# A change to a kernel

A Trainium2 kernel in raw Bass. Each change is traced through the code before it is run; then its result is given, and at the end why.

## The inputs

The reference program's inputs, by name, type and shape:

~~~text
x: float32 [64, 64, 128]
ctx_1024: float32 [64, 64, 128]
g_xattn: float32 [1]
g_ffn: float32 [1]
L0_xattn_ln1_g: float32 [128]
L0_xattn_ln1_b: float32 [128]
L0_xattn_ln2_g: float32 [128]
L0_xattn_ln2_b: float32 [128]
L0_xattn_Wq: float32 [128, 128]
L0_xattn_Wk: float32 [128, 128]
L0_xattn_Wv: float32 [128, 128]
L0_xattn_Wfc: float32 [128, 128]
L0_ffn_Wg: float32 [128, 8]
L0_ffn_Ws1: float32 [128, 256]
L0_ffn_Ws3: float32 [128, 256]
L0_ffn_Ws2: float32 [256, 128]
L0_ffn_We1: float32 [8, 128, 256]
L0_ffn_We3: float32 [8, 128, 256]
L0_ffn_We2: float32 [8, 256, 128]
~~~

## The kernel

This version passes the check below. Parts that the changes do not touch are left out, as marked.

~~~python
from contextlib import ExitStack
import concourse.bass as bass
from concourse import mybir
ALU = mybir.AluOpType
ACT = mybir.ActivationFunctionType
AX_X = mybir.AxisListType.X
F32 = mybir.dt.float32
F32R = mybir.dt.float32r
P = 128
EPS = 1e-5
def gated_attention_and_experts(nc, x, ctx_in, g_xattn, g_ffn, ln1_g, ln1_b, ln2_g, ln2_b,
                                wq, wk, wv, wfc, wg, ws1, ws3, ws2, we1, we3, we2, out, w_dram):
    B, L, D = x.shape
    E, _, F = we1.shape
    HEADS = 16
    HD = D // HEADS
    SCALE = float(HD) ** -0.5
    NT = B * L // P
    HG = HEADS // 2
    CG = HG * HD
    NE = E + 1
    FH = F // P
    CH = 4
    NC = NT // CH
    CT = CH * P
# ... lines 26 to 35 stand in the diff
    with ExitStack() as stack:
        def sb(name, shape, dt=F32):
            return stack.enter_context(nc.sbuf_tensor(name, shape, dt))
        def sem(name):
            return stack.enter_context(nc.semaphore(name))
        x_sb = sb("x_sb", [P, NT, D])
        c_sb = sb("c_sb", [P, NT, D])
        w_raw = sb("w_raw", [P, WALL])
        w_hi = sb("w_hi", [P, WALL], F32R)
        w_lo = sb("w_lo", [P, WALL], F32R)
        xT_hi = sb("xT_hi", [P, NC, CT], F32R)
        xT_lo = sb("xT_lo", [P, NC, CT], F32R)
        wq_sb = sb("wq_sb", [P, D])
        wk_sb = sb("wk_sb", [P, D])
# ... lines 50 to 57 stand in the diff
        gate3 = sb("gate3", [P, 1])
        ident = sb("ident", [P, P])
        head_ab = sb("head_ab", [P, 2, HG])
# ... lines 61 to 70 left out
        norm = sb("norm", [P, 2, 2, D])
        sT = sb("sT", [P, 2, D])
        tT = sb("tT", [P, 2, D])
        k_st = sb("k_st", [P, 2, 2, L])
        k_mask = sb("k_mask", [P, 2, 2, HG, L])
        q_blk = sb("q_blk", [P, 2, 2, P])
# ... lines 77 to 79 left out
        probT = sb("probT", [P, 2, NHP, P])
        inv_sum = sb("inv_sum", [P, NHP, 2])
        attn = sb("attn", [P, 2, D])
        attnT = sb("attnT", [P, 2, D])
        stats2 = sb("stats2", [P, 6])
        mv2 = sb("mv2", [P, 2, 2])
        xT_f32 = sb("xT_f32", [P, 2, D])
        xn2 = sb("xn2", [P, 2, D])
        order = sb("order", [P, E])
        top1 = sb("top1", [P, NT])
        top2 = sb("top2", [P, NT])
        rank = sb("rank", [P, NT])
        share = sb("share", [P, NT])
        wgt = sb("wgt", [P, NT, E])
        wb = [t[:, 0:CH * E * P].rearrange("p (k e q) -> p k e q", k=CH, e=E)
              for t in (w_raw, c_sb[:, :, :].rearrange("p t d -> p (t d)"))]
# ... lines 96 to 118 stand in the diff
        small_in = sem("small_in")
        w_all_in = sem("w_all_in")
        out_done = sem("out_done")
        ident_zero = sem("ident_zero")
        consts_ready = sem("consts_ready")
        mask_step = sem("mask_step")
        mask_ready = sem("mask_ready")
        v_static = sem("v_static")
        gate_ready = sem("gate_ready")
# ... lines 128 to 131 left out
        scale_ready = sem("scale_ready")
        var2_done = sem("var2_done")
        tail_step = sem("tail_step")
# ... lines 135 to 141 stand in the diff
        k_masked = sem("k_masked")
        s_ready = sem("s_ready")
        max_done = sem("max_done")
# ... lines 145 to 150 left out
        attn_ready = sem("attn_ready")
        attn_turned = sem("attn_turned")
        attnT_ready = sem("attnT_ready")
        fc_ready = sem("fc_ready")
        x2_ready = sem("x2_ready")
        stats2_done = sem("stats2_done")
        aggr2_done = sem("aggr2_done")
        xT_f32_ready = sem("xT_f32_ready")
        xn2_ready = sem("xn2_ready")
        xn2_turned = sem("xn2_turned")
        xT_hi_ready = sem("xT_hi_ready")
# ... lines 162 to 169 stand in the diff
        g_ready = sem("g_ready")
        u_ready = sem("u_ready")
        silu_done = sem("silu_done")
# ... lines 173 to 176 left out
        wgt_ready = sem("wgt_ready")
        wgt_turned = sem("wgt_turned")
        wgtT_ready = sem("wgtT_ready")
        wgt_stored = sem("wgt_stored")
        wb_first = sem("wb_first")
        wb_in = [sem("wb_even_in"), sem("wb_odd_in")]
        uw_done = sem("uw_done")
        yT_ready = sem("yT_ready")
# ... lines 185 to 191 stand in the diff
            for t in range(FIRST, LOOP_FROM):
                step(t, t % 2)
            with eng.Fori(0, (LOOP_TO - LOOP_FROM) // 2) as j:
                for u in range(2):
                    step(j * 2 + (LOOP_FROM + u), (LOOP_FROM + u) % 2)
            for t in range(LOOP_TO, LAST + 1):
                step(t, t % 2)
        def within(i):
            return not isinstance(i, int) or 0 <= i < NT
        def reused(i, n=2):
            return not isinstance(i, int) or i >= n
        UNITS = 2 * NE
        def expert_units(eng, first, unit):
            first()
            for n in range(UNITS):
                unit(0, n, True)
            with eng.Fori(1, NC // 2 - 1) as j:
                for n in range(UNITS):
                    unit(j, n, True)
            for n in range(UNITS):
                unit(NC // 2 - 1, n, n < UNITS - 1)
# ... lines 213 to 216 left out
        def chunk_before(j, n, slot):
            if n % NE != slot or (isinstance(j, int) and j == 0 and n == slot):
                return None
            return chunk_of(j, n) - 1
        def w_up(w, e, which, f):
            at = e * UP + which * F + f * P
            return w[:, at:at + P]
        def w_down(w, e, f):
            at = WUP + (e * FH + f) * D
            return w[:, at:at + D]
# ... lines 227 to 242 stand in the diff
            sp.dma_start(up[:, 0:E, 1, :], we3.rearrange("e d f -> d e f")).then_inc(w_all_in, 16)
            sp.dma_start(up[:, E, 0, :], ws1).then_inc(w_all_in, 16)
# ... lines 245 to 258 stand in the diff
                    if c == 0:
                        sp.dma_start(wb[0][:, :, 0:2, :], src[:, 0:2, :].partition_broadcast(P)).then_inc(wb_first, 16)
                        sp.dma_start(wb[0][:, :, 2:E, :], src[:, 2:E, :].partition_broadcast(P)).then_inc(wb_in[0], 16)
                    else:
                        sp.dma_start(wb[c % 2], src.partition_broadcast(P)).then_inc(wb_in[c % 2], 16)
                if c >= 2:
                    o = slice((c - 2) * CH, (c - 1) * CH)
                    sp.wait_ge(result_ready, c - 1)
                    sp.dma_start(ot[:, o, :], x_sb[:, o, :]).then_inc(out_done, 16)
            sp.wait_ge(out_done, 16 * NC)
        @block.gpsimd
        def _(pool):
            pool.memset(ident[:, :], 0.0).then_inc(ident_zero, 1)
            pool.memset(head_ab[:, :, :], 1.0).then_inc(mask_step, 1)
            pool.wait_ge(ident_zero, 1)
            pool.affine_select(out=ident[:, :], in_=ident[:, :], compare_op=ALU.not_equal, fill=1.0, base=0,
                               pattern=[[-1, P]], channel_multiplier=1).then_inc(consts_ready, 1)
            pool.wait_ge(mask_step, 1)
            pool.affine_select(out=head_ab[:, :, :], in_=head_ab[:, :, :], compare_op=ALU.is_ge, fill=0.0, base=0,
                               pattern=[[-CG, 2], [-HD, HG]], channel_multiplier=1).then_inc(mask_step, 1)
            pool.wait_ge(mask_step, 2)
            pool.affine_select(out=head_ab[:, :, :], in_=head_ab[:, :, :], compare_op=ALU.is_ge, fill=0.0,
                               base=HD - 1, pattern=[[CG, 2], [HD, HG]], channel_multiplier=-1).then_inc(mask_step, 1)
            pool.wait_ge(mask_step, 3)
            pool.tensor_tensor(head_mask[:, :], head_ab[:, 0, :], head_ab[:, 1, :], ALU.add).then_inc(mask_ready, 1)
# ... lines 284 to 286 left out
            i.then_inc(consts_ready, 1)
# ... lines 288 to 291 left out
            def step(t, b):
# ... lines 293 to 295 left out
                if within(i):
# ... lines 297 to 301 left out
                    pool.tensor_tensor(var_eps[:, :], mv[:, b, :, 1], eps[:, :], ALU.add).then_inc(scale_step, 1)
# ... lines 303 to 306 left out
                    pool.tensor_tensor(var_x[:, :], mv[:, b, 1, 1:2], one, ALU.mult).then_inc(scale_step, 1)
                    pool.wait_ge(scale_step, at + 3)
                    pool.tensor_tensor(var_x[:, :], var_x[:, :], one, ALU.mult).then_inc(scale_step, 1)
                    pool.wait_ge(scale_step, at + 4)
                    pool.tensor_tensor(var_b_eps[:, 0:1], var_x[:, :], eps[:, 0:1], ALU.add).then_inc(scale_step, 1)
                if within(i2):
                    pool.wait_ge(aggr2_done, i2 + 1)
                    pool.tensor_tensor(var_b_eps[:, 1:2], mv2[:, b, 1:2], eps[:, 0:1], ALU.add).then_inc(var2_done, 1)
                    pool.wait_ge(var2_done, i2 + 1)
                if within(i):
# ... lines 317 to 323 left out
                    pool.tensor_tensor(one, rstd_b[:, b, 0:1], one, ALU.mult).then_inc(scale_ready, 1)
                    pool.wait_ge(scale_ready, i + 1)
                elif within(i2):
# ... lines 327 to 330 left out
                    pool.wait_ge(tail_step, i2 - (NT - 6) + 1)
                i = t + 1
                if within(i):
                    pool.wait_ge(k_out, i + 1)
                    if reused(i):
                        pool.wait_ge(s_ready, i - 1)
                    shape = [P, 2, HG, L]
                    pool.tensor_tensor(k_mask[:, m, :, :, :],
                                       k_st[:, m, :, :].unsqueeze(2).broadcast_to(shape),
                                       head_mask[:, :].unsqueeze(1).unsqueeze(3).broadcast_to(shape),
                                       ALU.mult).then_inc(k_masked, 1)
                i = t - 5
                if within(i):
# ... lines 344 to 351 stand in the diff
            attention_steps(pool, step)
            def low(j, n, f):
# ... lines 354 to 356 left out
                pool.tensor_tensor(h_lo[:, m, f, :], h[:, f, :], h_hi[:, m, f, :].bitcast(F32),
                                   ALU.subtract).then_inc(h_lo_done, 1)
            def unit(j, n, more):
# ... lines 360 to 362 left out
            expert_units(pool, lambda: [low(0, 0, f) for f in range(FH)], unit)
        @block.scalar
        def _(act):
            for t, src in ((wq_sb, wq), (wk_sb, wk), (wv_sb, wv), (wfc_sb, wfc)):
                act.dma_start(t[:, :], src).then_inc(w_in, 16)
            for k, src in enumerate((ln1_g, ln1_b, ln2_g, ln2_b)):
                act.dma_start(ln_sb[:, k:k + 1], src.rearrange("(d a) -> d a", a=1)).then_inc(small_in, 16)
            for k, src in enumerate((g_xattn, g_ffn)):
                act.dma_start(gate_raw[:, k:k + 1], src.partition_broadcast(P)).then_inc(small_in, 16)
# ... lines 372 to 377 stand in the diff
                if within(i):
                    act.wait_ge(s_shifted, i + 1)
                    act.activation(prob[:, m, :, :], prob[:, m, :, :], ACT.Exp, scale=SCALE).then_inc(exp_done, 1)
                if within(t):
                    if isinstance(t, int) and t == 0:
                        act.wait_ge(v_static, 2)
                    if reused(t):
                        act.wait_ge(o_ready, t - 1)
                    for s in range(2):
                        r = slice(L * s, L * s + L)
                        last = act.activation(v_mov[r, b, :, :, HD * s:HD * s + HD],
                                              p_v[r, :, :, :].rearrange("p a h d -> p h a d"), ACT.Copy)
                    last.then_inc(v_out, 1)
                i = t + 1
# ... lines 392 to 420 stand in the diff
                        act.wait_ge(prob_turned, i * 2 + half + 1)
                        if reused(i) and half == 0:
# ... lines 423 to 446 stand in the diff
                    act.wait_ge(g_ready, u * FH + f + 1)
                    act.activation(ps[:, 2 * f, :], ps[:, 2 * f, :], ACT.Silu).then_inc(silu_done, 1)
            def high(j, n):
                u = j * UNITS + n
                m = n % 2
                for f in range(FH):
                    act.wait_ge(h_done, u * FH + f + 1)
                    if not (isinstance(j, int) and j == 0 and n < 2):
                        act.wait_ge(y_ready, u - 1)
                    act.activation(h_hi[:, m, f, :], h[:, f, :], ACT.Copy).then_inc(h_hi_done, 1)
            def unit(j, n, more):
# ... lines 458 to 463 stand in the diff
            def take_sums(c, m):
                act.wait_ge(y_ready, c * NE + NE)
                if not (isinstance(c, int) and c == 0):
                    act.wait_ge(y_turned, c)
                act.activation(yT, ps[:, 4 + m, :], ACT.Copy).then_inc(yT_ready, 1)
# ... lines 469 to 471 left out
            expert_units(act, first, unit)
            take_sums(NC - 1, 1)
        @block.vector
        def _(dve):
            dve.memset(q_blk[:, :, :, :], 0.0)
            dve.memset(v_mov[:, :, :, :, :], 0.0).then_inc(v_static, 1)
# ... lines 478 to 483 stand in the diff
                    if reused(t + 3, 1):
                        dve.wait_ge(aggr_done, t + 3)
# ... lines 486 to 499 stand in the diff
                        dve.wait_ge(prob_turned, (t - 1) * 2)
                    dve.tensor_reduce(row_max[:, b, :], p_s, AX_X, ALU.max).then_inc(max_done, 1)
# ... lines 502 to 521 stand in the diff
                    dve.bn_stats(stats[:, 1, :], x_sb[:, i, :]).then_inc(stats_done, 1)
                i = t + 2
                if within(i):
                    dve.wait_ge(scale_ready, i + 1)
                    if reused(i):
                        dve.wait_ge(norm_turned, i - 1)
                    dve.tensor_scalar(norm[:, b, 0, :], c_sb[:, i, :], mv[:, b, 0, 0:1], scale_in[:, b, 0:1],
                                      ALU.subtract, ALU.mult)
                    dve.tensor_scalar(norm[:, b, 1, :], x_sb[:, i, :], mv[:, b, 1, 0:1], scale_in[:, b, 1:2],
                                      ALU.subtract, ALU.mult).then_inc(norm_ready, 1)
                i = t - 4
                if within(i):
                    if within(t + 2):
                        dve.wait_ge(scale_ready, t + 3)
                    else:
                        dve.wait_ge(tail_step, i - (NT - 6) + 1)
                    if reused(i):
# ... lines 539 to 544 stand in the diff
                        dve.wait_ge(xn2_ready, t - 4)
                if within(t + 3):
                    dve.wait_ge(stats_done, t + 4)
                i = t - 1
                if within(i):
                    dve.wait_ge(o_ready, i + 1)
                    for s in range(2):
                        r = slice(L * s, L * s + L)
                        last = dve.reciprocal(inv_sum[r, :, :], p_o[r, :, s, 2 * HD:VW])
                    last.then_inc(inv_done, 1)
                if within(t - 3):
                    dve.bn_aggr(mv2[:, m, :], stats2[:, :]).then_inc(aggr2_done, 1)
# ... lines 557 to 559 left out
                if within(i):
                    dve.wait_ge(inv_done, i + 1)
                    if reused(i):
                        dve.wait_ge(attn_turned, i - 1)
                    for s in range(2):
                        r = slice(L * s, L * s + L)
                        last = dve.tensor_tensor(
                            attn[r, m, :].rearrange("p (h s d) -> p h s d", s=2, d=HD),
# ... lines 568 to 608 stand in the diff
                m = (n // NE) % 2
                first = isinstance(j, int) and j == 0
                for f in range(FH):
# ... lines 612 to 623 left out
                    if e == E:
                        dve.tensor_scalar(uw[:, f, :], ps[:, 2 * f + 1, :], gate3[:, 0:1], None,
                                          ALU.mult).then_inc(uw_done, 1)
                    else:
                        dve.tensor_tensor(uw[:, f, :].rearrange("p (k q) -> p k q", k=CH),
                                          ps[:, 2 * f + 1, :].rearrange("p (k q) -> p k q", k=CH),
                                          wb[m][:, :, e, :], ALU.mult).then_inc(uw_done, 1)
                for f in range(FH):
# ... lines 632 to 635 left out
                    dve.tensor_tensor(h[:, f, :], ps[:, 2 * f, :], uw[:, f, :], ALU.mult).then_inc(h_done, 1)
            def add_sums(c):
                o = slice(c * CH, (c + 1) * CH) if isinstance(c, int) else bass.ts(c, CH)
                dve.wait_ge(y_turned, c + 1)
                dve.tensor_tensor(x_sb[:, o, :], ps[:, 6, :].rearrange("p (k d) -> p k d", k=CH), x_sb[:, o, :],
                                  ALU.add).then_inc(result_ready, 1)
# ... lines 642 to 647 stand in the diff
            expert_units(dve, lambda: hidden(0, 0), unit)
            add_sums(NC - 1)
        @block.tensor
# ... lines 651 to 656 stand in the diff
                if within(i):
                    pe.wait_ge(norm_ready, i + 1)
                    if reused(i, 1):
                        pe.wait_ge(sT_ready, i)
                    if within(t - 6):
                        pe.wait_ge(xT_f32_ready, t - 5)
                    pe.transpose(p_in[:, 0, :], norm[:, m, 0, :], ident[:, :])
                    pe.transpose(p_in[:, 1, :], norm[:, m, 1, :], ident[:, :]).then_inc(norm_turned, 1)
                if within(t):
                    pe.wait_ge(q_out, t + 1)
                    pe.wait_ge(k_masked, t + 1)
                    if reused(t, 1):
                        pe.wait_ge(s_shifted, t)
                    for g in range(2):
# ... lines 671 to 697 stand in the diff
                    pe.wait_ge(exp_done, i + 1)
                    flat = prob[:, m, :, :].rearrange("p h k -> p (h k)")
                    for half in range(2):
                        if reused(i, 1):
                            pe.wait_ge(probT_done, i * 2 - 1 + half)
                        for hp in range(half * NHP // 2, (half + 1) * NHP // 2):
# ... lines 704 to 712 stand in the diff
                    pe.wait_ge(xn2_ready, i + 1)
                    if not within(t + 1) and reused(i, 1):
                        pe.wait_ge(xT_f32_ready, i)
                    pe.transpose(p_x2, xn2[:, m, :], ident[:, :]).then_inc(xn2_turned, 1)
                i = t - 1
                if within(i):
                    pe.wait_ge(v_out, i + 1)
                    pe.wait_ge(probT_done, i * 2 + 2)
                    if reused(i, 1):
                        pe.wait_ge(attn_ready, i)
                    for hp in range(NHP):
                        last = pe.matmul(p_o[:, hp, :, :].rearrange("p b v -> p (b v)"), probT[:, m, hp, :],
# ... lines 725 to 744 stand in the diff
                e = expert_of(n)
                first = isinstance(j, int) and j == 0
                for f in range(FH):
                    for which, done, free in ((1, u_ready, uw_done), (0, g_ready, h_done)):
                        if not (first and n == 0):
                            pe.wait_ge(free, (u - 1) * FH + f + 1)
                        o = ps[:, 2 * f + which, :]
                        pe.matmul(o, w_up(w_hi, e, which, f), xT_hi[:, c, :], start=True, stop=False)
                        pe.matmul(o, w_up(w_hi, e, which, f), xT_lo[:, c, :], start=False, stop=False)
                        pe.matmul(o, w_up(w_lo, e, which, f), xT_hi[:, c, :], start=False, stop=True).then_inc(done, 1)
            def unit(j, n, more):
                if more:
                    up(j, n + 1)
# ... lines 758 to 760 left out
                first = isinstance(j, int) and j == 0
                for f in range(FH):
                    pe.wait_ge(h_lo_done, u * FH + f + 1)
                    if f == 0 and e == E and not (first and n <= NE):
                        pe.wait_ge(yT_ready, chunk_of(j, n) - 1)
                    o = ps[:, 4 + n // NE, :]
                    head = e == E and f == 0
                    tail = e == E - 1 and f == FH - 1
                    hi = h_hi[:, m, f, :]
                    pe.matmul(o, w_down(w_hi, e, f), hi, start=head, stop=False)
# ... lines 771 to 776 stand in the diff
            def turn_sums(c):
                pe.wait_ge(yT_ready, c + 1)
                if not (isinstance(c, int) and c == 0):
                    pe.wait_ge(result_ready, c)
# ... lines 781 to 794 stand in the diff
        'L0_ffn_Ws2', 'L0_ffn_We1', 'L0_ffn_We3', 'L0_ffn_We2']
_OUTS = [((64, 64, 128), 'float32')]
def kernel(**inputs):
# ... lines 798 to 807 left out
    for i, (shape, dtype) in enumerate(_OUTS):
# ... lines 809 to 815 left out
~~~

## The check

Each version is built for the chip and then run in the instruction-level simulator with its race detector on. The run must end, and the outputs must be finite and agree with the reference within bounds. A version can fail by a data race, a semaphore race, a deadlock, NaN or inf, wrong values, a read of memory that it has not written, or a refusal by the build. The simulator fills memory that was never written with NaN and refuses most reads of bytes that still belong to an earlier tile.

## Change 1, to the kernel above

~~~diff
--- before.py
+++ after.py
@@ -26,10 +26,13 @@
     UP = 2 * F
     WUP = NE * UP
     WALL = WUP + NE * FH * D
-    WSL = WALL // NT
+    WSL = 2 * P
+    SPLITS = WALL // WSL
+    WS_FROM = NT - SPLITS
+    HT = NT // 2
     VW = 2 * HD + 2
     NHP = HEADS // 2
-    assert B % 2 == 0 and L == 64 and D == P and WALL % NT == 0 and NC % 2 == 0
+    assert B % 2 == 0 and L == 64 and D == P and WALL % WSL == 0 and 0 < WS_FROM < 6 and HT * E == P and NC % 2 == 0
     xt = x.rearrange("(t b) l d -> (b l) t d", b=2)
     ct = ctx_in.rearrange("(t b) l d -> (b l) t d", b=2)
     ot = out.rearrange("(t b) l d -> (b l) t d", b=2)
@@ -50,8 +53,6 @@
         wv_sb = sb("wv_sb", [P, D])
         wfc_sb = sb("wfc_sb", [P, D])
         wg_raw = sb("wg_raw", [P, E])
-        wg_hi = sb("wg_hi", [P, E], F32R)
-        wg_lo = sb("wg_lo", [P, E], F32R)
         ln_sb = sb("ln_sb", [P, 4])
         gate_raw = sb("gate_raw", [P, 2])
         gate = sb("gate", [P, 2])
@@ -96,23 +97,26 @@
         prob_flat = prob[:, :, :, :].rearrange("p b h k -> p (b h k)")
         h = prob_flat[:, 0:FH * CT].rearrange("p (f q) -> p f q", f=FH)
         uw = prob_flat[:, FH * CT:2 * FH * CT].rearrange("p (f q) -> p f q", f=FH)
-        gt, gt2, pick1, pick2, key = (
-            probT[:, k // NHP, k % NHP:k % NHP + 2, :].rearrange("p a (t e) -> p (a t) e", e=E)
-            for k in range(0, 10, 2))
-        wgtT = probT[:, 1, 4:6, :]
         yT = k_mask[:, 0, :, :, :].rearrange("p a h k -> p (a h k)")[:, 0:CT]
         h_hi = sb("h_hi", [P, 2, FH, CT], F32R)
         h_lo = sb("h_lo", [P, 2, FH, CT], F32R)
+        def routing_place(half, k):
+            return c_sb[:, k, :] if half == 0 else probT[:, 0, k, :]
+        def by_tile(v):
+            return v.rearrange("p (t e) -> p t e", e=E)
+        WGT_T = 5
         ps = stack.enter_context(nc.psum_tensor("ps", [P, 8, 512], F32))
         p_in = ps[:, 0, 0:2 * D].rearrange("p (a d) -> p a d", a=2)
         p_x2 = ps[:, 0, 2 * D:3 * D]
-        p_kq = ps[:, 1, 0:4 * L].rearrange("p (a l) -> p a l", a=4)
+        p_q = ps[:, 1, 0:2 * L].rearrange("p (a l) -> p a l", a=2)
         p_v = ps[:, 1, 256:256 + 2 * CG].rearrange("p (a h d) -> p a h d", a=2, d=HD)
         p_s = ps[:, 2:4, :].rearrange("p g (h k) -> p (g h) k", k=L)
         p_pT = ps[:, 4:6, :]
         p_o = ps[:, 6, 0:NHP * 2 * VW].rearrange("p (h b v) -> p h b v", h=NHP, b=2)
         p_out = ps[:, 7, 0:D]
-        p_wT = ps[:, 7, 0:2 * P].rearrange("p (a q) -> p a q", a=2)
+        p_k = ps[:, 7, D:D + 2 * L].rearrange("p (a l) -> p a l", a=2)
+        p_wT = ps[:, 7, D:D + P]
+        p_logit = ps[:, 7, 2 * D:2 * D + NT * E].rearrange("p (t e) -> p t e", e=E)
         x_in = [sem(f"x_in{i}") for i in range(4)]
         c_in = [sem(f"c_in{i}") for i in range(4)]
         w_in = sem("w_in")
@@ -135,7 +139,8 @@
         norm_ready = sem("norm_ready")
         norm_turned = sem("norm_turned")
         sT_ready = sem("sT_ready")
-        kqv_ready = sem("kqv_ready")
+        k_ready = sem("k_ready")
+        qv_ready = sem("qv_ready")
         k_out = sem("k_out")
         q_out = sem("q_out")
         v_out = sem("v_out")
@@ -162,8 +167,6 @@
         xT_lo_ready = sem("xT_lo_ready")
         w_hi_ready = sem("w_hi_ready")
         w_split = sem("w_split")
-        wg_hi_ready = sem("wg_hi_ready")
-        wg_split = sem("wg_split")
         logits_ready = sem("logits_ready")
         gate_exp = sem("gate_exp")
         route = sem("route")
@@ -185,7 +188,7 @@
         y_turned = sem("y_turned")
         result_ready = sem("result_ready")
         block = stack.enter_context(nc.Block())
-        FIRST, LAST = -3, NT + 4
+        FIRST, LAST = -3, NT + 5
         LOOP_FROM = 6
         LOOP_TO = LOOP_FROM + 2 * ((NT - 3 - LOOP_FROM) // 2)
         def attention_steps(eng, step):
@@ -227,16 +230,26 @@
         def xT_tile(t, i):
             flat = t[:, :, :].rearrange("p c t -> p (c t)")
             return flat[:, i * P:(i + 1) * P] if isinstance(i, int) else flat[:, bass.ts(i, P)]
+        def splits(t):
+            return not isinstance(t, int) or WS_FROM <= t < NT
         def w_slice(t):
+            t = t - WS_FROM
             return slice(t * WSL, (t + 1) * WSL) if isinstance(t, int) else bass.ts(t, WSL)
+        ROUTE_PARTS = 5
+        EXP_STEP = NT - 4
+        ROUTE_STEP = NT - 3
+        TURN_STEP = NT + 1
+        ROUTE_SLOT = 1
+        TURN_SLOT = 7
+        IN_FROM = [0, 4, LOOP_FROM + 2, 20]
         @block.sync
         def _(sp):
-            q = NT // 4
-            sp.dma_start(c_sb[:, 0:q, :], ct[:, 0:q, :]).then_inc(c_in[0], 16)
-            sp.dma_start(x_sb[:, 0:q, :], xt[:, 0:q, :]).then_inc(x_in[0], 16)
-            for k in range(1, 4):
-                sp.dma_start(c_sb[:, k * q:(k + 1) * q, :], ct[:, k * q:(k + 1) * q, :]).then_inc(c_in[k], 16)
-                sp.dma_start(x_sb[:, k * q:(k + 1) * q, :], xt[:, k * q:(k + 1) * q, :]).then_inc(x_in[k], 16)
+            for k, (i0, i1) in enumerate(zip(IN_FROM, IN_FROM[1:] + [NT])):
+                sp.dma_start(c_sb[:, i0:i1, :], ct[:, i0:i1, :]).then_inc(c_in[k], 16)
+                sp.dma_start(x_sb[:, i0:i1, :], xt[:, i0:i1, :]).then_inc(x_in[k], 16)
+                if k == 0:
+                    sp.wait_ge(small_in, 16 * 7)
+                    sp.wait_ge(w_in, 64)
             up = w_raw[:, 0:WUP].rearrange("p (e w f) -> p e w f", e=NE, w=2)
             down = w_raw[:, WUP:WALL].rearrange("p (e d) -> p e d", e=NE * FH)
             sp.dma_start(up[:, 0:E, 0, :], we1.rearrange("e d f -> d e f")).then_inc(w_all_in, 16)
@@ -245,14 +258,18 @@
             sp.dma_start(up[:, E, 1, :], ws3).then_inc(w_all_in, 16)
             sp.dma_start(down[:, 0:E * FH, :], we2.rearrange("e (h f) d -> f (e h) d", f=P)).then_inc(w_all_in, 16)
             sp.dma_start(down[:, E * FH:NE * FH, :], ws2.rearrange("(h f) d -> f h d", f=P)).then_inc(w_all_in, 16)
-            sp.wait_ge(wgtT_ready, 1)
-            for half in range(2):
-                rows = w_dram[half * NT // 2:(half + 1) * NT // 2, :, :].rearrange("t e q -> (t e) q")
-                sp.dma_start(rows, wgtT[:, half, :]).then_inc(wgt_stored, 16)
-            sp.wait_ge(wgt_stored, 32)
-            sp.wait_ge(w_split, NT)
+            def store_weights(half):
+                sp.wait_ge(wgtT_ready, half + 1)
+                rows = w_dram[half * HT:(half + 1) * HT, :, :].rearrange("t e q -> (t e) q")
+                sp.dma_start(rows, routing_place(half, WGT_T)).then_inc(wgt_stored, 16)
+            store_weights(0)
+            sp.wait_ge(w_split, SPLITS)
             for c in range(NC + 2):
                 if c < NC:
+                    if c == 2:
+                        store_weights(1)
+                    if c in (0, NC // 2):
+                        sp.wait_ge(wgt_stored, 16 if c == 0 else 32)
                     if c >= 2:
                         sp.wait_ge(uw_done, FH * NE * (c - 1))
                     src = w_dram[c * CH:(c + 1) * CH, :, :]
@@ -344,8 +361,8 @@
                     pool.wait_ge(xT_f32_ready, i + 1)
                     pool.tensor_tensor(xT_tile(xT_lo, i), xT_f32[:, m, :], xT_tile(xT_hi, i).bitcast(F32),
                                        ALU.subtract).then_inc(xT_lo_ready, 1)
-                if within(t):
-                    pool.wait_ge(w_hi_ready, t + 1)
+                if splits(t):
+                    pool.wait_ge(w_hi_ready, t - WS_FROM + 1)
                     s = w_slice(t)
                     pool.tensor_tensor(w_lo[:, s], w_raw[:, s], w_hi[:, s].bitcast(F32),
                                        ALU.subtract).then_inc(w_split, 1)
@@ -372,6 +389,12 @@
             act.dma_start(wg_raw[:, :], wg).then_inc(small_in, 16)
             act.wait_ge(small_in, 16 * 7)
             act.activation(gate[:, :], gate_raw[:, :], ACT.Tanh).then_inc(gate_ready, 1)
+            def gate_exponentials(half):
+                act.activation(by_tile(routing_place(half, 0)), p_logit[:, half * HT:(half + 1) * HT, :], ACT.Exp,
+                               scale=-1.0).then_inc(gate_exp, 1)
+            def take_weights(half):
+                act.wait_ge(wgt_turned, half + 1)
+                act.activation(routing_place(half, WGT_T), p_wT, ACT.Copy).then_inc(wgtT_ready, 1)
             def step(t, b):
                 m = 1 - b
                 i = t - 1
@@ -392,29 +415,28 @@
                 if within(i):
                     act.wait_ge(norm_turned, i + 1)
                     if reused(i):
-                        act.wait_ge(kqv_ready, i - 1)
+                        act.wait_ge(qv_ready, i - 1)
                     act.activation(sT[:, m, :], p_in[:, 0, :], ACT.Identity, bias=ln_sb[:, 1:2], scale=ln_sb[:, 0:1])
                     act.activation(tT[:, m, :], p_in[:, 1, :], ACT.Identity, bias=ln_sb[:, 3:4],
                                    scale=ln_sb[:, 2:3]).then_inc(sT_ready, 1)
+                if within(t + 1):
+                    act.wait_ge(k_ready, t + 2)
+                if within(t - 2):
+                    act.wait_ge(attn_turned, t - 1)
+                if isinstance(t, int) and t == EXP_STEP:
+                    gate_exponentials(0)
+                if isinstance(t, int) and t == TURN_STEP:
+                    take_weights(0)
+                i = t + 1
+                if within(i):
+                    if reused(i):
+                        act.wait_ge(k_masked, i - 1)
+                    act.activation(k_st[:, m, :, :], p_k, ACT.Copy).then_inc(k_out, 1)
                 i = t - 2
                 if within(i):
-                    act.wait_ge(attn_turned, i + 1)
                     if reused(i):
                         act.wait_ge(fc_ready, i - 1)
                     act.activation(attnT[:, b, :], p_out, ACT.Copy).then_inc(attnT_ready, 1)
-                i = t + 1
-                if within(i):
-                    act.wait_ge(kqv_ready, i + 1)
-                    if reused(i):
-                        act.wait_ge(k_masked, i - 1)
-                        act.wait_ge(s_ready, i - 1)
-                    act.activation(k_st[:, m, :, :], p_kq[:, 0:2, :], ACT.Copy).then_inc(k_out, 1)
-                    if isinstance(i, int) and i == 0:
-                        act.wait_ge(v_static, 1)
-                    for s in range(2):
-                        r = slice(L * s, L * s + L)
-                        last = act.activation(q_blk[r, m, :, r], p_kq[r, 2:4, :], ACT.Copy)
-                    last.then_inc(q_out, 1)
                 i = t - 1
                 if within(i):
                     for half in range(2):
@@ -423,24 +445,33 @@
                             act.wait_ge(o_ready, i - 1)
                         act.activation(probT[:, m, half * NHP // 2:(half + 1) * NHP // 2, :].rearrange("p h q -> p (h q)"),
                                        p_pT[:, half, :], ACT.Copy).then_inc(probT_done, 1)
+                i = t + 1
+                if within(i):
+                    act.wait_ge(qv_ready, i + 1)
+                    if reused(i):
+                        act.wait_ge(s_ready, i - 1)
+                    if isinstance(i, int) and i == 0:
+                        act.wait_ge(v_static, 1)
+                    for s in range(2):
+                        r = slice(L * s, L * s + L)
+                        last = act.activation(q_blk[r, m, :, r], p_q[r, :, :], ACT.Copy)
+                    last.then_inc(q_out, 1)
                 i = t - 5
                 if within(i):
                     act.wait_ge(xn2_turned, i + 1)
                     act.activation(xT_tile(xT_hi, i), p_x2, ACT.Copy)
                     if reused(i):
                         act.wait_ge(xT_lo_ready, i - 1)
+                        act.wait_ge(logits_ready, i - 1)
                     act.activation(xT_f32[:, m, :], p_x2, ACT.Copy).then_inc(xT_f32_ready, 1)
-                if within(t):
-                    if isinstance(t, int) and t == 0:
+                if splits(t):
+                    if isinstance(t, int) and t == WS_FROM:
                         act.wait_ge(w_all_in, 96)
                     s = w_slice(t)
                     act.activation(w_hi[:, s], w_raw[:, s], ACT.Copy).then_inc(w_hi_ready, 1)
             attention_steps(act, step)
-            act.wait_ge(logits_ready, 1)
-            act.activation(gt[:, :, :], ps[:, 6, 0:NT * E].rearrange("p (t e) -> p t e", e=E), ACT.Exp,
-                           scale=-1.0).then_inc(gate_exp, 1)
-            act.wait_ge(wgt_turned, 1)
-            act.activation(wgtT, p_wT, ACT.Copy).then_inc(wgtT_ready, 1)
+            act.wait_ge(logits_ready, NT)
+            gate_exponentials(1)
             def silu(j, n):
                 u = j * UNITS + n
                 for f in range(FH):
@@ -458,6 +489,8 @@
                 if more:
                     silu(j, n + 1)
                     high(j, n + 1)
+                if isinstance(j, int) and (j, n) == (0, TURN_SLOT):
+                    take_weights(1)
                 c = chunk_before(j, n, 1)
                 if c is not None:
                     take_sums(c, (n // NE + 1) % 2)
@@ -478,6 +511,47 @@
             dve.wait_ge(v_static, 1)
             dve.memset(v_mov[0:L, :, :, :, 2 * HD:2 * HD + 1], 1.0)
             dve.memset(v_mov[L:P, :, :, :, 2 * HD + 1:2 * HD + 2], 1.0).then_inc(v_static, 1)
+            count = [0]
+            def then(instruction):
+                count[0] += 1
+                instruction.then_inc(route, 1)
+                dve.wait_ge(route, count[0])
+            full = [P, HT, E]
+            def spread(v):
+                return v.unsqueeze(2).broadcast_to(full)
+            def routing(half, part):
+                tiles = slice(half * HT, (half + 1) * HT)
+                gt, gt2, pick1, pick2, key = (by_tile(routing_place(half, k)) for k in range(5))
+                late = order[:, :].unsqueeze(1).broadcast_to(full)
+                def pick(scores, top, picked):
+                    then(dve.tensor_tensor(key, scores, spread(top), ALU.is_equal))
+                    then(dve.tensor_tensor(key, key, late, ALU.mult))
+                    then(dve.tensor_reduce(rank[:, tiles], key, AX_X, ALU.max))
+                    then(dve.tensor_tensor(picked, key, spread(rank[:, tiles]), ALU.is_equal))
+                if part == 0:
+                    if half == 0:
+                        then(dve.tensor_scalar(gate3[:, :], gate[:, 1:2], 1.0 / 3.0, None, ALU.mult))
+                    dve.wait_ge(gate_exp, half + 1)
+                    then(dve.tensor_scalar(gt, gt, 1.0, None, ALU.add))
+                    then(dve.reciprocal(gt, gt))
+                    then(dve.tensor_reduce(top1[:, tiles], gt, AX_X, ALU.max))
+                if part == 1:
+                    dve.wait_ge(consts_ready, 2)
+                    pick(gt, top1[:, tiles], pick1)
+                if part == 2:
+                    then(dve.scalar_tensor_tensor(out=gt2, in0=pick1, scalar=-4.0, in1=gt, op0=ALU.mult, op1=ALU.add))
+                    then(dve.tensor_reduce(top2[:, tiles], gt2, AX_X, ALU.max))
+                    then(dve.tensor_tensor(share[:, tiles], top1[:, tiles], top2[:, tiles], ALU.add))
+                    then(dve.reciprocal(share[:, tiles], share[:, tiles]))
+                if part == 3:
+                    pick(gt2, top2[:, tiles], pick2)
+                if part == 4:
+                    then(dve.tensor_scalar(share[:, tiles], share[:, tiles], gate3[:, 0:1], None, ALU.mult))
+                    then(dve.tensor_tensor(top1[:, tiles], top1[:, tiles], share[:, tiles], ALU.mult))
+                    then(dve.tensor_tensor(top2[:, tiles], top2[:, tiles], share[:, tiles], ALU.mult))
+                    then(dve.tensor_tensor(pick1, pick1, spread(top1[:, tiles]), ALU.mult))
+                    then(dve.tensor_tensor(pick2, pick2, spread(top2[:, tiles]), ALU.mult))
+                    dve.tensor_tensor(wgt[:, tiles, :], pick1, pick2, ALU.add).then_inc(wgt_ready, 1)
             def step(t, b):
                 m = 1 - b
                 if within(t + 3):
@@ -486,14 +560,6 @@
                     if reused(t + 3):
                         dve.wait_ge(norm_ready, t + 2)
                 i = t - 3
-                if within(i):
-                    if reused(i, 1):
-                        dve.wait_ge(aggr2_done, i)
-                    dve.wait_ge(fc_ready, i + 1)
-                    if isinstance(i, int) and i == 0:
-                        dve.wait_ge(gate_ready, 1)
-                    dve.scalar_tensor_tensor(out=x_sb[:, i, :], in0=p_out, scalar=gate[:, 0:1], in1=x_sb[:, i, :],
-                                             op0=ALU.mult, op1=ALU.add).then_inc(x2_ready, 1)
                 if within(t):
                     dve.wait_ge(s_ready, t + 1)
                     if reused(t):
@@ -502,20 +568,20 @@
                     dve.wait_ge(max_done, t + 1)
                     if within(i):
                         dve.wait_ge(x2_ready, i + 1)
+                        if reused(i, 1):
+                            dve.wait_ge(aggr2_done, i)
                     dve.tensor_tensor(prob[:, b, :, :], p_s,
                                       row_max[:, b, :].unsqueeze(2).broadcast_to([P, HEADS, L]),
                                       ALU.subtract).then_inc(s_shifted, 1)
                 elif within(i):
                     dve.wait_ge(x2_ready, i + 1)
+                    dve.wait_ge(aggr2_done, i)
                 if within(i):
                     dve.bn_stats(stats2[:, :], x_sb[:, i, :]).then_inc(stats2_done, 1)
                 i = t + 3
                 if within(i):
-                    if isinstance(i, int) and i == 0:
-                        dve.wait_ge(c_in[0], 16)
-                        dve.wait_ge(x_in[0], 16)
-                    if isinstance(i, int) and i == LOOP_FROM + 2:
-                        for k in range(1, 4):
+                    for k in range(4):
+                        if isinstance(i, int) and i == min(IN_FROM[k], LOOP_FROM + 2):
                             dve.wait_ge(c_in[k], 16)
                             dve.wait_ge(x_in[k], 16)
                     dve.bn_stats(stats[:, 0, :], c_sb[:, i, :])
@@ -539,6 +605,13 @@
                         dve.wait_ge(xn2_turned, i - 1)
                     dve.tensor_scalar(xn2[:, b, :], x_sb[:, i, :], mv2[:, b, 0:1], rstd_b[:, b, 1:2], ALU.subtract,
                                       ALU.mult).then_inc(xn2_ready, 1)
+                i = t - 2
+                if within(i):
+                    dve.wait_ge(fc_ready, i + 1)
+                    if isinstance(i, int) and i == 0:
+                        dve.wait_ge(gate_ready, 1)
+                    dve.scalar_tensor_tensor(out=x_sb[:, i, :], in0=p_out, scalar=gate[:, 0:1], in1=x_sb[:, i, :],
+                                             op0=ALU.mult, op1=ALU.add).then_inc(x2_ready, 1)
                 if within(t - 3):
                     dve.wait_ge(stats2_done, t - 2)
                     if reused(t - 3):
@@ -568,41 +641,11 @@
                             p_o[r, :, s, 0:2 * HD].rearrange("p h (s d) -> p h s d", s=2),
                             inv_sum[r, :, :].unsqueeze(3).broadcast_to([L, NHP, 2, HD]), ALU.mult)
                     last.then_inc(attn_ready, 1)
+                if isinstance(t, int) and 0 <= t - ROUTE_STEP < ROUTE_PARTS - 1:
+                    routing(0, t - ROUTE_STEP)
+                if isinstance(t, int) and t == TURN_STEP - 1:
+                    routing(0, ROUTE_PARTS - 1)
             attention_steps(dve, step)
-            dve.tensor_copy(wg_hi[:, :], wg_raw[:, :]).then_inc(wg_hi_ready, 1)
-            dve.wait_ge(wg_hi_ready, 1)
-            dve.tensor_tensor(wg_lo[:, :], wg_raw[:, :], wg_hi[:, :].bitcast(F32), ALU.subtract).then_inc(wg_split, 1)
-            count = [0]
-            def then(instruction):
-                count[0] += 1
-                instruction.then_inc(route, 1)
-                dve.wait_ge(route, count[0])
-            full = [P, NT, E]
-            def spread(v):
-                return v[:, :].unsqueeze(2).broadcast_to(full)
-            then(dve.tensor_scalar(gate3[:, :], gate[:, 1:2], 1.0 / 3.0, None, ALU.mult))
-            dve.wait_ge(gate_exp, 1)
-            then(dve.tensor_scalar(gt[:, :, :], gt[:, :, :], 1.0, None, ALU.add))
-            then(dve.reciprocal(gt[:, :, :], gt[:, :, :]))
-            late = order[:, :].unsqueeze(1).broadcast_to(full)
-            dve.wait_ge(consts_ready, 2)
-            for scores, top, pick in ((gt, top1, pick1), (gt2, top2, pick2)):
-                then(dve.tensor_reduce(top[:, :], scores[:, :, :], AX_X, ALU.max))
-                then(dve.tensor_tensor(key[:, :, :], scores[:, :, :], spread(top), ALU.is_equal))
-                then(dve.tensor_tensor(key[:, :, :], key[:, :, :], late, ALU.mult))
-                then(dve.tensor_reduce(rank[:, :], key[:, :, :], AX_X, ALU.max))
-                then(dve.tensor_tensor(pick[:, :, :], key[:, :, :], spread(rank), ALU.is_equal))
-                if pick is pick1:
-                    then(dve.scalar_tensor_tensor(out=gt2[:, :, :], in0=pick[:, :, :], scalar=-4.0, in1=gt[:, :, :],
-                                                  op0=ALU.mult, op1=ALU.add))
-            then(dve.tensor_tensor(share[:, :], top1[:, :], top2[:, :], ALU.add))
-            then(dve.reciprocal(share[:, :], share[:, :]))
-            then(dve.tensor_scalar(share[:, :], share[:, :], gate3[:, 0:1], None, ALU.mult))
-            then(dve.tensor_tensor(top1[:, :], top1[:, :], share[:, :], ALU.mult))
-            then(dve.tensor_tensor(top2[:, :], top2[:, :], share[:, :], ALU.mult))
-            then(dve.tensor_tensor(pick1[:, :, :], pick1[:, :, :], spread(top1), ALU.mult))
-            then(dve.tensor_tensor(pick2[:, :, :], pick2[:, :, :], spread(top2), ALU.mult))
-            dve.tensor_tensor(wgt[:, :, :], pick1[:, :, :], pick2[:, :, :], ALU.add).then_inc(wgt_ready, 1)
             def hidden(j, n):
                 u = j * UNITS + n
                 e = expert_of(n)
@@ -642,6 +685,8 @@
             def unit(j, n, more):
                 if more:
                     hidden(j, n + 1)
+                if isinstance(j, int) and j == 0 and 0 <= n - ROUTE_SLOT < ROUTE_PARTS:
+                    routing(1, n - ROUTE_SLOT)
                 c = chunk_before(j, n, 2)
                 if c is not None:
                     add_sums(c)
@@ -651,6 +696,10 @@
         def _(pe):
             pe.wait_ge(consts_ready, 1)
             pe.wait_ge(w_in, 64)
+            def turn_weights(half):
+                pe.wait_ge(wgt_ready, half + 1)
+                flat = wgt[:, half * HT:(half + 1) * HT, :].rearrange("p t e -> p (t e)")
+                pe.transpose(p_wT, flat, ident[:, :]).then_inc(wgt_turned, 1)
             def step(t, b):
                 m = 1 - b
                 i = t + 1
@@ -671,27 +720,28 @@
                         last = pe.matmul(ps[:, 2 + g, :], q_blk[:, b, g, :],
                                          k_mask[:, b, g, :, :].rearrange("p h k -> p (h k)"), start=True, stop=True)
                     last.then_inc(s_ready, 1)
+                if within(t - 3) or within(t - 6):
+                    pe.wait_ge(x2_ready, min(t - 2, NT) if isinstance(t, int) else t - 2)
+                i = t - 6
+                if within(i):
+                    pe.wait_ge(xT_f32_ready, i + 1)
+                    pe.matmul(p_logit[:, i, :], xT_f32[:, b, :], wg_raw[:, :], start=True,
+                              stop=True).then_inc(logits_ready, 1)
                 i = t + 1
                 if within(i):
                     pe.wait_ge(sT_ready, i + 1)
                     if reused(i, 1):
-                        pe.wait_ge(v_out, i)
-                    for which, w, src in ((0, wk_sb, sT), (1, wq_sb, tT)):
-                        for g in range(2):
-                            for s in range(2):
-                                pe.matmul(p_kq[L * s:L * s + L, 2 * which + g, :], w[:, g * CG:(g + 1) * CG],
-                                          src[:, m, L * s:L * s + L], start=True, stop=True)
-                    for s in range(2):
-                        for o in range(2):
-                            last = pe.matmul(p_v[L * o:L * o + L, s, :, :], sT[:, m, L * s:L * s + L],
-                                             wv_sb[:, :].rearrange("p (h o d) -> p o h d", o=2, d=HD)[:, o, :, :],
-                                             start=True, stop=True)
-                    last.then_inc(kqv_ready, 1)
+                        pe.wait_ge(k_out, i)
+                    for g in range(2):
+                        for s in range(2):
+                            last = pe.matmul(p_k[L * s:L * s + L, g, :], wk_sb[:, g * CG:(g + 1) * CG],
+                                             sT[:, m, L * s:L * s + L], start=True, stop=True)
+                    last.then_inc(k_ready, 1)
+                if isinstance(t, int) and t == TURN_STEP:
+                    turn_weights(0)
                 i = t - 2
                 if within(i):
                     pe.wait_ge(attn_ready, i + 1)
-                    if reused(i, 1):
-                        pe.wait_ge(x2_ready, i)
                     pe.transpose(p_out, attn[:, b, :], ident[:, :]).then_inc(attn_turned, 1)
                 i = t - 1
                 if within(i):
@@ -704,9 +754,25 @@
                             last = pe.transpose(ps[:, 4 + half, (hp % 4) * P:(hp % 4 + 1) * P],
                                                 flat[:, hp * P:(hp + 1) * P], ident[:, :])
                         last.then_inc(prob_turned, 1)
+                i = t + 1
+                if within(i):
+                    if reused(i, 1):
+                        pe.wait_ge(v_out, i)
+                    for g in range(2):
+                        for s in range(2):
+                            pe.matmul(p_q[L * s:L * s + L, g, :], wq_sb[:, g * CG:(g + 1) * CG],
+                                      tT[:, m, L * s:L * s + L], start=True, stop=True)
+                    for s in range(2):
+                        for o in range(2):
+                            last = pe.matmul(p_v[L * o:L * o + L, s, :, :], sT[:, m, L * s:L * s + L],
+                                             wv_sb[:, :].rearrange("p (h o d) -> p o h d", o=2, d=HD)[:, o, :, :],
+                                             start=True, stop=True)
+                    last.then_inc(qv_ready, 1)
                 i = t - 2
                 if within(i):
                     pe.wait_ge(attnT_ready, i + 1)
+                    if within(t + 1):
+                        pe.wait_ge(k_out, t + 2)
                     pe.matmul(p_out, attnT[:, b, :], wfc_sb[:, :], start=True, stop=True).then_inc(fc_ready, 1)
                 i = t - 5
                 if within(i):
@@ -725,20 +791,10 @@
                                          v_mov[:, m, hp, :, :].rearrange("p b v -> p (b v)"), start=True, stop=True)
                     last.then_inc(o_ready, 1)
             attention_steps(pe, step)
+            pe.wait_ge(w_split, SPLITS)
             pe.wait_ge(xT_lo_ready, NT)
-            pe.wait_ge(wg_split, 1)
-            pe.wait_ge(attn_ready, NT)
-            for i in range(NT):
-                o = ps[:, 6, i * E:(i + 1) * E]
-                pe.matmul(o, xT_tile(xT_hi, i), wg_hi[:, :], start=True, stop=False)
-                pe.matmul(o, xT_tile(xT_lo, i), wg_hi[:, :], start=False, stop=False)
-                last = pe.matmul(o, xT_tile(xT_hi, i), wg_lo[:, :], start=False, stop=True)
-            last.then_inc(logits_ready, 1)
-            pe.wait_ge(w_split, NT)
             pe.wait_ge(s_shifted, NT)
-            pe.wait_ge(gate_exp, 1)
             pe.wait_ge(probT_done, 2 * NT)
-            pe.wait_ge(x2_ready, NT)
             def up(j, n):
                 u = j * UNITS + n
                 c = chunk_of(j, n)
@@ -771,6 +827,9 @@
                     pe.matmul(o, w_down(w_lo, e, f), hi, start=False, stop=False)
                     last = pe.matmul(o, w_down(w_hi, e, f), h_lo[:, m, f, :], start=False, stop=tail)
                 last.then_inc(y_ready, 1)
+                if isinstance(j, int) and (j, n) == (0, TURN_SLOT):
+                    pe.wait_ge(gate_exp, 2)
+                    turn_weights(1)
                 c = chunk_before(j, n, 2)
                 if c is not None:
                     turn_sums(c)
@@ -781,14 +840,7 @@
                 for k in range(CH):
                     last = pe.transpose(ps[:, 6, k * P:(k + 1) * P], yT[:, k * P:(k + 1) * P], ident[:, :])
                 last.then_inc(y_turned, 1)
-            def first_unit():
-                up(0, 0)
-                pe.wait_ge(wgt_ready, 1)
-                flat = wgt[:, :, :].rearrange("p t e -> p (t e)")
-                for half in range(2):
-                    last = pe.transpose(p_wT[:, half, :], flat[:, half * P:(half + 1) * P], ident[:, :])
-                last.then_inc(wgt_turned, 1)
-            expert_units(pe, first_unit, unit)
+            expert_units(pe, lambda: up(0, 0), unit)
             turn_sums(NC - 1)
 _INS = ['x', 'ctx_1024', 'g_xattn', 'g_ffn', 'L0_xattn_ln1_g', 'L0_xattn_ln1_b', 'L0_xattn_ln2_g', 'L0_xattn_ln2_b',
         'L0_xattn_Wq', 'L0_xattn_Wk', 'L0_xattn_Wv', 'L0_xattn_Wfc', 'L0_ffn_Wg', 'L0_ffn_Ws1', 'L0_ffn_Ws3',
~~~

### Trace

1. The hunks, in order.
 - Constants: WSL, SPLITS, WS_FROM, HT and the assert.
 - `wg_hi`/`wg_lo` dropped.
 - Routing scratch moves to `routing_place`: `c_sb[:, k, :]` for half 0, `probT[:, 0, k, :]` for half 1.
 - PSUM: `p_q` stays in bank 1; `p_k` and `p_logit` join `p_out` and `p_wT` in bank 7.
 - `kqv_ready` becomes `k_ready` and `qv_ready`; the wg semaphores go.
 - LAST = NT+5; split and routing step constants; new input DMA chunks; `store_weights` by half.
 - Pool and ACT: splits shifted, k/q copies separated, exponentials and weight copies by half.
 - DVE: `routing` in parts, the x2 update moved to i = t-2, post-loop routing removed.
 - PE: logits per tile in fp32, k and qv separated, `turn_weights`, post-loop waits trimmed.

2. Constants. x is 64x64x128, so NT=32. HT*E==P gives E=8, NE=9. `up` fills banks 2f+which below bank 4, so FH=2, F=256. WUP=4608, WALL=6912, WSL=256, SPLITS=27, WS_FROM=5; the assert holds. LOOP_TO=6+2*11=28, LAST=37. Splits run at t=5..31, giving slices 0..26, and `w_hi_ready` is awaited as t-4, which is 1..27. The `w_all_in` wait sits at t=5, which is unrolled. Closed.

3. Inputs. IN_FROM=[0,4,8,20]. DVE waits chunk 0 at i=0, chunk 1 at i=4 (t=1), chunks 2 and 3 at i=8 (t=5). Every first read is covered. SP's wait on `small_in` 112 counts 4+2+1 ACT DMAs, and ACT issues them with nothing in front but other DMAs. No hang.

4. Does anything in bank 7 collide? PE in step t: wait `x2_ready` t-2, logits(t-6), k(t+1) after `k_out`, attn transpose(t-2), then fc(t-2) after `attnT_ready` and `k_out` t+2. ACT waits `k_ready` t+2 and `attn_turned` t-1 before either bank-7 copy. So at t=10, ACT reads only after k(11) and transpose(8), and PE touches banks 4, 5 and 1 until both copies have signalled. DVE reads `p_out` after `fc_ready`, and the next step's PE wait `min(t-2, NT)` covers it: t=3 waits 1, t=34 waits 32. At t=2 no earlier x2 exists. The Trainium skill states collisions per bank and quadrant, reads included; ACT's reads precede fc and DVE's follow it, so those two readers are also apart.

5. The special bank-7 reads. At t=28 `gate_exponentials(0)` precedes the k copy on ACT; that copy's `k_out` 30 gates fc. It needs logits 0..15, written by t=21, and ACT's wait on `k_ready` 30 is later on PE. At t=33 `turn_weights(0)` runs before the attn transpose of tile 31; ACT waits `attn_turned` 32 and `wgt_turned` 1, reads, then copies attnT, whose signal gates fc. At t=33, x2_ready 31 has protected the write. `p_k` was last read at t=30. Half 1: logits 31 at t=37, ACT waits 32, PE waits `gate_exp` 2 before `turn_weights(1)`. Expert work uses banks 0-6 only. Does start=True erase old logits? It clears bits, not data, and no logit accumulates.

6. Deadlock in the moved x2. DVE step t now waits `fc_ready` t-1 before aggr2(t-3). PE's fc(t-2) needs attnT(t-2), k_out(t+1), probs(t-1). ACT's sT(t+1) needs `norm_turned` from norm(t+1), DVE step t-1. exp(t-1) needs DVE step t-1. k_st(t+1) needs `k_masked` t, tile t-1, from Pool step t-2. s(t) needs k_masked tile t, Pool step t-1. Part of Pool's i and i2 assignment is left out; the printed tail constant and aggr2 indices fit i2=t-3, so Pool step t-1 needs aggr2 from DVE step t-1. `v_out` t+1 comes early in ACT step t. No edge returns to the rest of DVE step t. stats2(t-3) reads x2 from step t-1, and `aggr2_done` is waited on in both branches.

7. Bank 1 and q/v. q(t+1) waits `v_out` t+1, and `q_out` t+1 was awaited by s(t) earlier in the step. ACT copies q after `qv_ready`; `sT`/`tT` reuse waits `qv_ready` i-1, later on PE than k. Closed.

8. Logits. `xT_f32` tile i is written in slot 1-b at t=i+5, which is i%2, and read in slot b at t=i+6, also i%2. The overwrite waits `logits_ready` i-1, met by PE step t-1. `wg_raw` arrived before ACT's 112 wait, and `xT_f32_ready` carries that to PE. The operands are both F32, moving 8 columns inside one bank.

9. Routing on DVE. Parts 0..3 run at t=29..32, part 4 also at t=32; half 1 runs at units 1..5. All are unrolled, so `count` matches issue order, and each `then` waits for its result. `c_sb` tiles 0..5 were normalised by t=3. Half 1 uses `probT` slot 0, last read for tile 30 at t=31; `logits_ready` 32 is later on PE. gate3 is written in half 0, ahead of any expert use.

10. Does wb overwrite live scratch? wb[1] spans all 4096 columns of `c_sb`, including the half-0 weight row. SP waits `wgt_stored` 16 before c=0, hence before c=1; that store depends on the finished half-0 routing. wb[0] overlays `w_raw`, and `w_split` 27 precedes it. c=4 waits 32 before reading the second half. Rows of the two stores are disjoint from chunks 0..3. The 16 wait precedes issue of the second store, so counts do not mix.

11. Unit order. ACT's `take_weights(1)` at unit 7 needs PE's turn at unit 7, which needs `h_lo` of unit 7 (Pool unit 6, behind ACT unit 6) and `wgt_ready` 2 (DVE unit 5). ACT's high(8) before it needs y of unit 6. SP's c=2 then proceeds; chunks 0 and 1 are already loaded. No cycle.

12. Removed PE waits. `attn_ready` 32 is met at t=33, `x2_ready` 32 at t=34, `gate_exp` 1 follows from `wgt_ready` 1. Bank 0's last ACT read is covered by `xT_f32_ready` 32 at t=37. Banks 2-5 keep `s_shifted` and `probT_done`. `w_split`, `xT_lo_ready` remain.

13. Weighing: no fault followed. The riskiest new access is the sharing of bank 7 by five writers and two reading engines; the waits of steps 4 and 5, `pe.wait_ge(x2_ready, min(t - 2, NT) ...)` and `pe.wait_ge(k_out, t + 2)` among them, close it. A pass is forecast, with the unseen Pool lines as the remaining doubt.

Verdict before the run: it passes the check (chance of passing: 86 in 100).

### Result

The version passed the check.

## Why change 1 passed

A near version failed with a data race:

~~~text
PsumBankConflict: PSUM bank conflict (core 0): PE WRITE(ps) and the earlier Activation READ(ps) both use PSUM bank 7, partitions 0-31, and nothing orders them: the earlier instruction is Activation instruction #397 and engine PE is only synchronized with Activation instructions through #396.
Prior Instruction I-1207 : ACT Activation out=[dt.float32@c_sb_set:[[4096, 128], [1, 128]]] in=[dt.float32@ps_set+3840:[[4096, 128], [1, 128]], 0, -1, 0] func=ActivationFunctionType.Exp  update:S[gate_exp]++1
[cut]
~~~

From that version to this one:

~~~diff
--- before.py
+++ after.py
@@ -424,18 +424,18 @@
                 if within(t - 2):
                     act.wait_ge(attn_turned, t - 1)
-                i = t + 1
-                if within(i):
-                    if reused(i):
-                        act.wait_ge(k_masked, i - 1)
-                    act.activation(k_st[:, m, :, :], p_k, ACT.Copy).then_inc(k_out, 1)
-                i = t - 2
-                if within(i):
-                    if reused(i):
-                        act.wait_ge(fc_ready, i - 1)
-                    act.activation(attnT[:, b, :], p_out, ACT.Copy).then_inc(attnT_ready, 1)
                 if isinstance(t, int) and t == EXP_STEP:
                     gate_exponentials(0)
                 if isinstance(t, int) and t == TURN_STEP:
                     take_weights(0)
+                i = t + 1
+                if within(i):
+                    if reused(i):
+                        act.wait_ge(k_masked, i - 1)
+                    act.activation(k_st[:, m, :, :], p_k, ACT.Copy).then_inc(k_out, 1)
+                i = t - 2
+                if within(i):
+                    if reused(i):
+                        act.wait_ge(fc_ready, i - 1)
+                    act.activation(attnT[:, b, :], p_out, ACT.Copy).then_inc(attnT_ready, 1)
                 i = t - 1
                 if within(i):
~~~

The easiest place to break was bank 7. It now holds `p_out`, `p_k`, `p_wT` and `p_logit`, so ACT's one-off reads sit beside PE's matmuls.

The line that holds it is the position of `gate_exponentials(0)`: ahead of the `k_st` and `attnT` copies, and behind ACT's waits on `k_ready` and `attn_turned`. At t=28 PE has finished k(29) and transpose(26). PE's next bank-7 write is fc(26), which waits for `attnT_ready` 27 and `k_out` 30. Both increments come from ACT instructions behind the Exp, and the Trainium skill's PSUM page gives ACT's queue as strict FIFO. Waiting for them therefore covers the Exp.

The near version put the Exp after both copies. Its message names an ACT Exp read at `ps_set+3840`, which is 7·512+256, the start of `p_logit`. It says PE is synchronized only through #396 (likely the attnT copy) while the Exp is #397. The PE writer's own line is cut; it is likely fc(26).

`take_weights(0)` at t=33 is kept right the same way, by the attnT copy after it; the near version's message does not name it.

The rule, from the message and the PSUM page, is that two engines on one bank and quadrant must be ordered even at disjoint columns.

On a chip. No chip run of this version is shown, and a pass in the simulator leaves that open.

The trace in hindsight. The forecast was right. Step 5 decided it: at t=28 `gate_exponentials(0)` precedes the k copy, whose `k_out` 30 gates fc, and at t=33 the turned weights are read before the attnT copy that gates fc. Step 4 supplied the order of PE's bank-7 writes around those reads.

Steps 10 and 6 each hold a false statement, and neither carries the verdict. Step 10 says that the rows of both stores are disjoint from chunks 0..3. The half-0 store writes tiles 0..15, which are exactly chunks 0..3, and the wait on `wgt_stored` 16 before c=0 orders those reads. Only the second store's rows are disjoint.

Step 6 guessed i2=t-3 for left-out Pool lines, and the printed slots do not fit it. Pool reads `mv2[:, b, 1:2]`, while DVE writes tile t-3 into slot m and reads tile t-4 from slot b, so with the tail constant i2 is t-4. Pool step t-1 then needs aggr2 from DVE step t-2, an earlier step, so the conclusion stands. The pass shows that the run ended without deadlock, which settles the doubt step 13 kept open, but it does not print that index.

To carry over. When a one-off PSUM read is added to a bank that another engine keeps writing, check that that engine's next write to the bank waits for the read's own increment, or that the read is issued before the compute instruction (not a nop or a DMA) on its engine whose increment releases that write, not after it.
